# A change to a kernel

A Trainium2 kernel in raw Bass. Each change is traced through the code before it is run; then its result is given, and at the end why.

## The inputs

The reference program's inputs, by name, type and shape:

~~~text
L0_attn_x: float32 [4, 1024, 512]
L0_attn_norm1_w: float32 [512]
L0_attn_wq: float32 [512, 256]
L0_attn_wk: float32 [512, 256]
L0_attn_wv: float32 [512, 512]
L0_attn_w_ig: float32 [512, 8]
L0_attn_b_ig: float32 [8]
L0_attn_w_fg: float32 [512, 8]
L0_attn_b_fg: float32 [8]
L0_attn_w_og: float32 [512, 512]
L0_attn_mh_w: float32 [512]
L0_attn_w_out: float32 [512, 512]
L0_attn_norm2_w: float32 [512]
L0_attn_w_gate: float32 [512, 2048]
L0_attn_w_up: float32 [512, 2048]
L0_attn_w_down: float32 [2048, 512]
L0_ffn_lut: float32 [16]
L0_ffn_gate_idx: int32 [1376, 512]
L0_ffn_up_idx: int32 [1376, 512]
L0_ffn_down_idx: int32 [512, 1376]
~~~

## The kernel

This version passes the check below. Parts that the changes do not touch are left out, as marked.

~~~python
import concourse.bass as bass
from concourse import mybir
from contextlib import ExitStack
import numpy as np
P = 128
D = 512
KT = D // P
H = 8
DQ = 32
DV = 64
VS = DV + 1
G = 2
HG = H // G
BATCH, SEQ = 4, 1024
TOK = 512
NB = TOK // P
HALVES = SEQ // TOK
FF, INTER, LUT = 2048, 1376, 16
NF = -(-INTER // P)
NFP = 12
NM = FF // P
# ... lines 22 to 79 left out
    def __init__(self, sem, per_pass, names, credit=0, ahead=0):
        self.sem, self.per_pass, self.names, self.credit, self.ahead = sem, per_pass, names, credit, ahead
# ... lines 82 to 84 left out
        b, half = at
# ... lines 86 to 93 left out
    def __init__(self, sem, per_pass, names, early, credit=0):
# ... lines 95 to 103 left out
class Tiles:
    def __init__(self, sems, per_pass, done):
        self.gate = Steps(sems["pe_gate"], per_pass, ["done"], credit=done)
        self.up = Steps(sems["pe_up"], per_pass, ["done"], credit=2 + done)
        self.down = Steps(sems["pe_down"], per_pass, ["done"], credit=2 + done)
        self.tanh = Steps(sems["act_tanh"], per_pass, ["done"], credit=done)
        self.hid = Steps(sems["act_hid"], per_pass, ["hi"], credit=done)
        self.gated = Steps(sems["vec_gate"], per_pass, ["done"], credit=1 + done)
        self.hm = Steps(sems["vec_hm"], per_pass, ["done"], credit=1 + done)
        self.low = Steps(sems["pool_hid"], per_pass, ["lo"], credit=1 + done)
def program(nc, x, w_attn, w_gates, norm1, b_gates, mh_w, norm2, w_mlp, lut, idx, out):
# ... lines 115 to 117 left out
    with ctx:
        def sb(name, shape, dt=f32):
            return ctx.enter_context(nc.sbuf_tensor(name, shape, dt))
        def sem(name):
            return ctx.enter_context(nc.semaphore(name))
# ... lines 123 to 130 left out
        WQ = [sb(f"qk_w_{s}", [P, KT, D], f32r) for s in ("hi", "lo")]
        with nc.sbuf_tensor("look_w", [P, 16, D], f32) as look_w:
# ... lines 133 to 135 left out
        WVO = [sb(f"vo_w_{s}", [P, 2, KT, D], f32r) for s in ("hi", "lo")]
        WO = [sb(f"out_w_{s}", [P, KT, D], f32r) for s in ("hi", "lo")]
# ... lines 138 to 142 left out
        with nc.sbuf_tensor("first_rows", [P, 12, D], f32) as first_rows:
            pass
        W3 = sb("gud", [P, 2, 3, 2, D], f32r)
        XN = [sb(f"xn_{i}", [P, NB, D]) for i in range(2)]
        XH = [[sb(f"act{i}_{s}", [P, KT, TOK], f32r) for s in ("hi", "lo")] for i in range(2)]
        th = sb("th", [P, TOK])
        hm = sb("hm", [P, TOK])
# ... lines 150 to 155 stand in the diff
        va = sb("va", [P, NB * H * VS + P - VS])
        qbd = sb("qbd", [P, HG, P])
        ar = sb("ar", [P, HG, P])
# ... lines 159 to 173 left out
        tf = sb("tf", [P, NB, H])
        ef = sb("ef", [P, NB, H])
        st6 = sb("st6", [P, NB, 6])
# ... lines 177 to 182 stand in the diff
        rh = sb("rh", [P, H])
        ident = sb("ident", [P, P])
        maskd = sb("maskd", [P, P])
# ... lines 186 to 195 left out
        def og(half):
            return XN[1 - half]
        def rows(at):
            o = first_rows[:, 8:12, :] if here(at, SECOND) else XN[1 - at[1]]
# ... lines 200 to 217 left out
        xn_first = first_rows[:, 0:NB, :]
        ar2, ex2, ct2, qbd2 = [first_rows[:, NB + i, :].rearrange("p (h n) -> p h n", h=HG) for i in range(4)]
        rest = [look_w[:, i * NB:(i + 1) * NB, :] for i in range(4)]
# ... lines 221 to 226 left out
        ACC = [ctx.enter_context(nc.psum_tensor(f"acc{i}", [P, D], f32)) for i in range(NB)]
        GB = ctx.enter_context(nc.psum_tensor("gate_bank", [P, TOK], f32))
        UB = ctx.enter_context(nc.psum_tensor("up_bank", [P, TOK], f32))
# ... lines 230 to 235 left out
        ld_dn = [sem(f"ld_dn{i}") for i in range(2)]
# ... lines 237 to 270 left out
        vec_w = sem("vec_w")
# ... lines 272 to 290 left out
        act_qkT = Steps(sem("act_qkT"), NB, ["part", "done"])
        act_v = Steps(sem("act_v"), NB, ["done"])
        act_o = Steps(sem("act_o"), NB, ["done"])
# ... lines 294 to 299 stand in the diff
        vec_o = Steps(sem("vec_o"), NB, ["done"])
        vec_qkT = Steps(sem("vec_qkT"), NB, ["lo"], credit=-NB)
        vec_unit = Steps(sem("vec_unit"), UNITS, ["weights", "before", "heads", "update", "state"])
        vec_norm = Steps(sem("vec_norm"), NB, ["size", "floor", "inverse", "divided", "squares", "sums", "mean", "scaled", "gated"])
        vec_hoT = Steps(sem("vec_hoT"), NB, ["lo"])
        vec_x1 = Steps(sem("vec_x1"), NB, ["x1", "stats", "mv", "ms", "ms2"])
# ... lines 306 to 316 stand in the diff
        pool_norm = Steps(sem("pool_norm"), NB, ["root"])
        pool_x1 = Steps(sem("pool_x1"), NB, ["root"])
        pool_ln = Steps(sem("pool_ln"), 1, ["root", "root1"], ahead=1)
        vec_rest = Steps(sem("vec_rest"), 2 * NB, ["done"], credit=1 - BATCH * HALVES * 2 * NB)
# ... lines 321 to 331 left out
        GHO = Tiles(tile_sems, NF, BATCH * HALVES * (NM - NF))
        POOL_CONSTS = 9
        IDENT_DONE = 3
        FIRST, SECOND, TAIL = (0, 0), (0, 1), (BATCH, 0)
        def here(at, place):
            return isinstance(at[0], int) and at == place
        def previous(at):
            return at[0], at[1] - 1
# ... lines 340 to 375 left out
        def raw_part(m):
            return raw_mlp[:, (0, 2, 1, 3)[m % 4], 0:3 * D].rearrange("p (g n) -> p g n", g=3)
# ... lines 378 to 383 stand in the diff
        def pj_bank(at, n):
            return ACC[2 + n % 2] if here(at, SECOND) and n < 2 * NB else AB[n % 2]
        def chunk_stored(e, at, i):
            e.wait_ge(st_qk[i], at[0] * (HALVES * 32) + (at[1] * 32 + 32))
# ... lines 388 to 392 left out
        def stack_loaded(at, u):
            return at[0] * (HALVES * NB * 96) + ((at[1] - 1) * NB + u // 2 + 1) * 96
        def max_loaded(at, j):
            return at[0] * (HALVES * NB * 8) + (at[1] * NB // 2 + j // 2 + 1) * 16
        def raw_w(kind, k):
            return XN[1][:, k, :] if kind == 1 else raw_gu[:, k // 2, (k % 2) * D:(k % 2 + 1) * D]
        def w_part(s, kind):
            return WQ[s] if kind == 0 else WVO[s][:, kind - 1, :, :] if kind < 3 else WO[s]
        def loads(of, at, t):
            b, half = at
            if of is MLP:
                return b * (NM * 16) + ((half * NM + t) // 2 + 1) * 16
            done = BATCH * HALVES * (NM - NF) // 2
            return b * (NF * 16) + (done + (half * NF + t) // 2 + 1) * 16
        def slot(of, at, t):
            return (at[1] * (NM if of is MLP else NF) + t) % 2
        PRE = (0, -1)
        def tiles_left(e, steps, at):
            if not here(at, FIRST):
                e.wait_ge(steps.sem, steps.before(previous(at)))
        def wait(e, steps, at, k, name="done"):
            e.wait_ge(steps.sem, steps.of(at, k, name))
        block = ctx.enter_context(nc.Block())
        @block.sync
        def _(sp):
            sp.sem_inc(ld_x[0], 16)
            sp.sem_inc(st_w, 16)
            for i in range(NB):
                sp.sem_inc(st_qk[i], 32)
            for z in range(2):
                sp.sem_inc(st_out[z], 16)
                sp.sem_inc(ld_gu[z], 16 * NM // 2)
                sp.sem_inc(ld_dn[z], 16 * NM // 2)
            for i in (2, 3):
                sp.dma_start(XN[0][:, i, :], x[i * P:(i + 1) * P, :]).then_inc(ld_first[i], 16)
# ... lines 428 to 602 left out
            sp.dma_start(ghost_parts[NF - 1, pad:P, 4 * D:6 * D], va[pad:P, 0:2 * D]).then_inc(st_pad, 16)
            sp.wait_ge(ld_vo[0], 32 + 32 * HALVES * (BATCH - 1))
            sp.wait_ge(ld_vo[1], 32 * HALVES * (BATCH - 1))
            sp.wait_ge(st_xt, 32 * (BATCH * HALVES - 1))
            sp.wait_ge(st_x1, 16 * BATCH * HALVES)
            blocks = [(BATCH + n // HALVES, n % HALVES) for n in range(BATCH * HALVES)]
            for n, at in enumerate(blocks):
                half = at[1]
                for t in range(NF):
# ... lines 612 to 618 left out
                    if t in (1, 2) and n + 1 < len(blocks):
                        if t == 1 and n:
                            wait(sp, GHO.up, blocks[n - 1], NF - 1)
# ... lines 622 to 624 left out
                    if t == 3:
                        if n:
                            wait(sp, vec_out, blocks[n - 1], NB - 1)
                            sp.dma_start(rows_of(out, (n - 1) * TOK), rest[1 - half]).then_inc(st_out[1 - half], 16)
                        else:
                            wait(sp, vec_out, (BATCH, -1), NB - 1)
                            sp.dma_start(rows_of(mlp_rows, (BATCH * HALVES - 1) * TOK), XN[0][:]).then_inc(st_mlp[0], 16)
                    if t == 4:
                        sp.wait_ge(st_out[half], 16 * (n // 2 + 1))
                        sp.dma_start(rest[half], rows_of(x, n * TOK)).then_inc(ld_rest[0], 16)
                    if t == 5:
                        sp.wait_ge(vec_rest.sem, vec_rest.before(at))
                        sp.dma_start(rest[2], rows_of(x1_rows, n * TOK)).then_inc(ld_rest[1], 16)
                    if t == 6:
# ... lines 639 to 641 left out
                        sp.dma_start(rest[3], rows_of(mlp_rows, n * TOK)).then_inc(ld_rest[2], 16)
            last = blocks[-1]
            for i in range(NB):
                first = (BATCH * HALVES - 1) * TOK + i * P
                wait(sp, vec_out, last, i)
                sp.dma_start(out[first:first + P, :], rest[last[1]][:, i, :]).then_inc(st_out[last[1]], 16)
# ... lines 648 to 650 left out
        def _(pe):
            pe.sem_inc(pe_unit.sem, 1)
            pe.sem_inc(MLP.up.sem, 2)
            pe.sem_inc(MLP.down.sem, 2)
# ... lines 655 to 663 left out
            def toks(i):
                return slice(i * P, (i + 1) * P)
            def proj(at, n, begin=0, end=3 * KT):
                kind, i = n // NB, n % NB
                if begin:
# ... lines 669 to 675 stand in the diff
                    pass
                elif n < 2:
                    wait(pe, vec_xT, previous(at), NB - 2 + n, "lo")
                elif n < NB + 2:
                    wait(pe, act_qk, at, n - 2, "k")
                elif n < 2 * NB + 2:
                    wait(pe, act_v, at, n - 2 - NB)
                else:
# ... lines 684 to 689 stand in the diff
                    mm.then_inc((pe_qk, pe_v, pe_o)[kind].sem, 1)
            def transposes(dst, srcs, stage):
                for k, s in enumerate(srcs):
                    mm = pe.transpose(dst[:, k * P:(k + 1) * P], s, ident[:])
                mm.then_inc(stage.sem, 1)
            def q_k_T(at, i):
                wait(pe, act_qk, at, i, "k")
                if i:
                    wait(pe, act_qkT, at, i - 1, "done")
                    if not here(at, FIRST):
                        wait(pe, vec_qkT, at, i - 1, "lo")
# ... lines 701 to 704 left out
            def unit_1(at, u):
# ... lines 706 to 719 left out
                if u % 2 and u >= 3:
                    wait(pe, vec_hoT, at, u // 2 - 1, "lo")
# ... lines 722 to 743 left out
            def ho_T(at, i):
# ... lines 745 to 749 left out
                elif i < NB - 1:
                    wait(pe, vec_hoT, at, i - 1, "lo")
                else:
                    wait(pe, act_qkT, SECOND, NB - 1, "done")
                    wait(pe, vec_qkT, SECOND, NB - 1, "lo")
                f = hn[:, :, :].rearrange("p h d -> p (h d)")
                transposes(ho_bank(at, i), [f[:, k * P:(k + 1) * P] for k in range(KT)], pe_hoT)
            def out_proj(at, i):
                wait(pe, vec_hoT, at, NB - 1, "lo")
# ... lines 759 to 767 left out
                split((ACC[i] if here(at, FIRST) else AB[i % 2])[:], [pair(XH[at[1]], S_, k, toks(i)) for k in range(KT)],
                      [pair(WO, S_, k, S_) for k in range(KT)]).then_inc(pe_out.sem, 1)
            def h2_T(at, i):
# ... lines 771 to 774 left out
                    wait(pe, vec_x1, at, i + 2, "x1")
                else:
                    wait(pe, vec_h2S, at, i - 2, "scaled")
# ... lines 778 to 784 stand in the diff
                    if i >= 2:
                        wait(pe, vec_xT, at, i - 2, "lo")
                elif i < 2:
                    wait(pe, vec_h2S, at, i + 2, "scaled")
                else:
                    wait(pe, MLP.gated if i == 2 else MLP.hm, previous(at), NM - 1)
                transposes(xt_bank(at, i), [src[:, i, k * P:(k + 1) * P] for k in range(KT)], pe_xT)
            def gate(of, at, t, act, stage=None):
                z = slot(of, at, t)
                if of is MLP and here(at, FIRST):
                    pe.wait_ge(mlp_lo[0], t + 1)
                else:
                    pe.wait_ge(ld_gu[z], loads(of, at, t))
                if t == 0 and stage:
                    wait(pe, act_qkT, stage, NB - 1, "done")
                    wait(pe, vec_qkT, stage, NB - 1, "lo")
                else:
                    wait(pe, of.gated, at, t - 1)
                if t == 0:
                    if of is MLP:
                        wait(pe, vec_h2T, at, NB - 1, "lo")
                        if not stage:
                            wait(pe, vec_xT, at, NB - 1, "lo")
                    elif here(at, TAIL):
                        wait(pe, vec_xT, previous(at), NB - 1, "lo")
                    else:
                        n = (at[0] - BATCH) * HALVES + at[1]
                        pe.wait_ge(ld_xt[n % 2], 32 * ((n + 1) // 2))
                    pe.sem_inc(pe_passed, 1)
                split(GB[:], [(W3[:, z, 0, 0, toks(k)], W3[:, z, 0, 1, toks(k)]) for k in range(KT)],
                      [pair(act, S_, k, S_) for k in range(KT)]).then_inc(of.gate.sem, 1)
            def up(of, at, t, act, stage=None):
                z = slot(of, at, t)
                if t == 0 and stage:
                    wait(pe, vec_rows, stage, 0, "factors")
                else:
# ... lines 821 to 826 stand in the diff
                    pe.wait_ge(vec_out.sem, vec_out.before(at))
                    if here(at, FIRST):
                        wait(pe, vec_h2S, at, NB - 1, "scaled")
                if of is MLP and here(at, FIRST):
                    pe.wait_ge(mlp_lo[1], t + 1)
                else:
                    pe.wait_ge(ld_dn[z], loads(of, at, t))
                wait(pe, of.hid, at, t, "hi")
                for i in range(NB):
                    for n in range(2):
                        pe.matmul(ACC[i][:], HH[0][:, toks(i)], W3[:, z, 2, n, :], start=t == 0 and n == 0, stop=False)
                wait(pe, of.low, at, t, "lo")
                for i in range(NB):
                    mm = pe.matmul(ACC[i][:], HH[1][:, toks(i)], W3[:, z, 2, 0, :], start=False, stop=t == last)
                mm.then_inc(of.down.sem, 1)
# ... lines 842 to 853 stand in the diff
                wait(pe, act_gates, at, 0, "logits")
                pe.sem_inc(pe_passed, 1)
                for i in range(NB):
                    mm = pe.transpose(UB[:, i * 4 * H:(i + 1) * 4 * H], gts(at)[:, toks(i)], ident[0:4 * H, 0:4 * H])
                mm.then_inc(pe_gates.sem, 1)
            def gate_rows(at):
                wait(pe, act_gates, at, 0, "log")
                if here(at, SECOND):
                    wait(pe, vec_hoT, FIRST, NB - 2, "lo")
                pe.sem_inc(pe_passed, 1)
                for i in range(NB):
                    mm = pe.transpose(UB[0:40, toks(i)], gt[:, i, :], ident[:])
                mm.then_inc(pe_gates.sem, 1)
            def factors(at):
                wait(pe, act_gates, at, 0, "exps")
                wait(pe, vec_rows, at, 0, "a")
                pe.sem_inc(pe_passed, 1)
# ... lines 871 to 978 left out
            for b in range(1, BATCH):
                for half in range(HALVES):
# ... lines 981 to 984 left out
            for n in range(BATCH * HALVES):
                at = (BATCH + n // HALVES, n % HALVES)
                for t in range(NF):
                    gate(GHO, at, t, XH[at[1]])
                    up(GHO, at, t, XH[at[1]])
# ... lines 990 to 996 stand in the diff
                wait(act, pe_xT, at, i)
                if not here(at, PRE) and not here(at, FIRST):
                    wait(act, MLP.up, previous(at), NM - 1)
                act.activation(XH[1 - at[1] % 2][0][:, :, i * P:(i + 1) * P], xt_bank(at, i)[:].rearrange("p (k n) -> p k n", k=KT),
                               ACT.Copy).then_inc(act_xT.sem, 1)
            def tanh(of, at, t, stage=None):
# ... lines 1003 to 1005 left out
                act.wait_ge(of.hm.sem, of.hm.of(at, t, "done") - 1)
                act.activation(th[:], GB[:], ACT.Tanh, scale=0.5).then_inc(of.tanh.sem, 1)
            def hid(of, at, t):
# ... lines 1009 to 1014 stand in the diff
                act.wait_ge(ld_const, 16 * 4)
                act.wait_ge(ld_wg, 16)
                for k in range(KT):
                    act.activation(WG[:, k, 0, :], raw_dn[:, k * 2 * H:(k + 1) * 2 * H], ACT.Copy, scale=n1[:, k:k + 1])\
                        .then_inc(act_w, 1)
            def weights_hi(kind):
                for k in range(KT):
                    if kind == 1:
                        act.wait_ge(ld_wv[k // 2], 16)
                    else:
                        act.wait_ge(ld_wr[k // 2], (16, 0, 32, 48)[kind])
                    if kind < 3:
                        act.activation(w_part(0, kind)[:, k, :], raw_w(kind, k), ACT.Copy, scale=n1[:, k:k + 1]).then_inc(act_w, 1)
                    else:
                        act.activation(w_part(0, kind)[:, k, :], raw_w(kind, k), ACT.Copy).then_inc(act_w, 1)
            def mlp_hi_(m, part):
                z = m % 2
                act.wait_ge(ld_mlp[m % 4], 16 * (m // 4 + 1))
                if m >= 2:
                    act.wait_ge((st_gu, st_dn)[part][z], 16 * (m // 2))
                    wait(act, (MLP.up, MLP.down)[part], FIRST, m - 2)
                kinds = slice(2, 3) if part else slice(0, 2)
                act.activation(W3[:, z, kinds, 0, :], raw_part(m)[:, kinds, :], ACT.Copy).then_inc(mlp_hi[part], 1)
# ... lines 1038 to 1047 left out
            def look_step(at, n, what):
# ... lines 1049 to 1070 left out
                else:
# ... lines 1072 to 1075 left out
                    ins = act.activation(level_of(n, what), bit0(), ACT.Identity, bias=lt[:, 2 * what:2 * what + 1],
                                         scale=ld[:, what:what + 1])
                ins.then_inc(look_act, 1)
                if what == "z" and n + 1 < (LEFT if here(at, TAIL) else PER_PAIR):
                    if n:
                        act.wait_ge(look_act, in_act(at, n - 1, "m3"))
                        act.wait_ge(look_b0, count(at, PER_PAIR, n))
                        act.sem_inc(act_passed, 1)
                    load_idx(at, n + 1)
            def upper(at, n):
                act.wait_ge(look_vec, in_vec(at, n, STEPS_V))
                if n > span_of(look_kind(at))[0]:
                    pair_stored(act, at, n - 1)
                act.activation(pair[:, 0, :].bitcast(f32r), level_of(n, 2), ACT.Copy).then_inc(ghost_hi, 1)
# ... lines 1090 to 1098 stand in the diff
                wait(act, pe_gates, at, 0, "logits")
                if here(at, SECOND):
                    wait(act, vec_o, FIRST, NB - 1)
                act.activation(gts(at)[:, :], UB[0:4 * H, :], ACT.Copy).then_inc(act_gates.sem, 1)
            def gate_logs(at):
                wait(act, vec_rows, at, 0, "biased")
                act.activation(gt[:, :, 0:H], gn2[:, :, 0:H], ACT.Tanh, scale=1 / CAP).then_inc(act_gates.sem, 1)
                act.activation(tf[:, :, :], gn2[:, :, H:], ACT.Tanh, scale=1 / CAP).then_inc(act_gates.sem, 1)
                wait(act, act_gates, at, 0, "tanh_f")
                act.activation(ef[:, :, :], tf[:, :, :], ACT.Exp, scale=-CAP).then_inc(act_gates.sem, 1)
                wait(act, act_gates, at, 0, "exp")
                act.activation(gt[:, :, 32:40], ef[:, :, :], ACT.Ln, bias=1.0).then_inc(act_gates.sem, 1)
            def gate_rows(at):
                wait(act, pe_gates, at, 0, "rows")
                if here(at, FIRST):
                    act.wait_ge(vec_w, 3 * KT)
# ... lines 1115 to 1118 left out
                act.activation(rows(at)[1], UB[32:40, :], ACT.Copy).then_inc(act_gates.sem, 1)
            def exps(at):
# ... lines 1121 to 1123 left out
                act.activation(rwe[96:96 + H, :], rows(at)[2], ACT.Copy).then_inc(act_gates.sem, 1)
# ... lines 1125 to 1128 left out
            def load_max(at, j):
                if j == 0:
                    act.wait_ge(st_max, at[0] * (HALVES * 16) + (at[1] * 16 + 16))
# ... lines 1132 to 1135 left out
            def qk(at, i):
# ... lines 1137 to 1143 left out
                act.activation(qn(at, i), bank[:, 0:H * DQ], ACT.Copy, scale=R1[:, 1, i:i + 1]).then_inc(act_qk.sem, 1)
                act.activation(kn_(at)[:, i, :], bank[:, H * DQ:], ACT.Copy, scale=R1[:, 0, i:i + 1]).then_inc(act_qk.sem, 1)
            def qkT_(at, i):
                wait(act, pe_qkT, at, i)
                both = GB[:, :].rearrange("p (z g n) -> p z g n", z=2, g=G)
                if here(at, FIRST):
                    for z in range(2):
                        act.activation(qkT_first[:, z, :, i * P:(i + 1) * P], both[:, z], ACT.Copy).then_inc(act_qkT.sem, 1)
# ... lines 1152 to 1154 left out
                act.activation(part_rows(at, i)[0], GB[:], ACT.Copy).then_inc(act_qkT.sem, 1)
                act.activation(qT[:, :, i * P:(i + 1) * P], both[:, 0], ACT.Copy).then_inc(act_qkT.sem, 1)
            def store_qk(at, i):
                if here(at, FIRST):
                    return
                wait(act, vec_qkT, at, i, "lo")
# ... lines 1161 to 1163 left out
            def v(at, i):
# ... lines 1165 to 1167 left out
                act.activation(va_(at)[:, i * H * VS:(i + 1) * H * VS].rearrange("p (h d) -> p h d", h=H)[:, :, 0:DV],
                               pj_bank(at, NB + i)[:].rearrange("p (h d) -> p h d", h=H), ACT.Copy,
                               scale=r1[at[1]][:, 0, i:i + 1]).then_inc(act_v.sem, 1)
# ... lines 1171 to 1215 left out
            def qbd_(at, u):
# ... lines 1217 to 1220 left out
                for h in range(HG):
                    act.activation(pick(at, u, qbd, qbd2)[:, h, :], qkT_first[:, 0, g, j * P:(j + 1) * P], ACT.Copy,
                                   scale=bdm[:, h:h + 1]).then_inc(act_qbd.sem, 1)
            def unit(at, u):
# ... lines 1225 to 1233 left out
                for h in range(HG):
                    ins = act.activation(pick(at, u, ex, ex2)[:, h, :], mq[:, j % 2, g * HG + h, :], ACT.Exp,
                                         bias=rn[:, c + h:c + h + 1], scale=-1.0)
# ... lines 1237 to 1241 left out
            def units_first():
# ... lines 1243 to 1283 left out
                for i in range(NB):
# ... lines 1285 to 1287 left out
                    act.activation(XH[0][0][:, :, i * P:(i + 1) * P], ct[:, :, :] if i % 2 else qbd[:, :, :],
                                   ACT.Copy).then_inc(act_h2T.sem, 1)
# ... lines 1290 to 1294 left out
            def tiles(at):
                mb = previous(at)
                stage = None if here(at, TAIL) else at
                def h2_T(i):
                    wait(act, vec_h2S, at, i, "scaled")
                    wait(act, pe_out, at, i)
                    act.activation(XH[at[1]][0][:, :, i * P:(i + 1) * P], ct[:, :, :] if i % 2 else qbd[:, :, :],
                                   ACT.Copy).then_inc(act_h2T.sem, 1)
                for t in range(NM):
# ... lines 1304 to 1319 left out
                    if looks(at) and not stage:
                        if t == 0:
                            act.wait_ge(ld_vo[0], 32 + 32 * HALVES * (BATCH - 1))
                            act.wait_ge(ld_vo[1], 32 * HALVES * (BATCH - 1))
# ... lines 1324 to 1332 left out
                if stage:
                    for i in range(NB):
                        x_T(at, i)
                hid(MLP, mb, NM - 1)
# ... lines 1337 to 1339 left out
            for b in range(1, BATCH):
                for half in range(HALVES):
# ... lines 1342 to 1346 left out
            tiles(TAIL)
            for n in range(BATCH * HALVES):
# ... lines 1349 to 1355 stand in the diff
                dve.sem_inc(steps.sem, 1)
            def ln_stats(at, xs, par, loads):
                if not here(at, PRE):
                    dve.wait_ge(ld_x[par], loads)
                for i in range(NB):
                    if here(at, PRE):
                        dve.wait_ge(ld_first[i], 16)
                    dve.bn_stats(st6[:, i, :], xs[:, i, :]).then_inc(vec_ln.sem, 1)
                wait(dve, vec_ln, at, 0, f"stats{NB - 1}")
                dve.sem_inc(vec_passed, 1)
                for i in range(NB):
                    dve.bn_aggr(mv[:, i, :], st6[:, i, :]).then_inc(vec_ln.sem, 1)
# ... lines 1368 to 1383 stand in the diff
            def gates_lo():
                for k in range(KT):
                    dve.wait_ge(act_w, k + 1)
                    dve.scalar_tensor_tensor(WG[:, k, 1, :], raw_dn[:, k * 2 * H:(k + 1) * 2 * H], n1[:, k:k + 1],
                                             WG[:, k, 0, :].bitcast(f32), ALU.mult, ALU.subtract).then_inc(vec_w, 1)
            def weights_lo(kind, ks=range(KT)):
                for k in ks:
                    dve.wait_ge(act_w, (kind + 1) * KT + k + 1)
                    dve.scalar_tensor_tensor(w_part(1, kind)[:, k, :], raw_w(kind, k), n1[:, k:k + 1],
# ... lines 1393 to 1412 stand in the diff
            def const(ins):
                nonlocal n
                n += 1
                ins.then_inc(vec_const, 1)
            const(dve.tensor_reduce(bdm[:], ident[:].rearrange("p (h d) -> p h d", h=HG), AX.X, ALU.add))
            const(dve.tensor_copy(rep[:, :, :], ident[0:H, 0:H].unsqueeze(2).to_broadcast([H, H, DQ])))
            const(dve.tensor_scalar(mhb[:], mhb[:], 0.5, None, ALU.mult))
            const(dve.tensor_tensor(ld[:], lt[:, 1::2], lt[:, 0::2], ALU.subtract))
            weights_lo(1)
# ... lines 1422 to 1435 left out
            def choose(at, n, q):
# ... lines 1437 to 1441 left out
                dve.sem_inc(vec_passed, 1)
                dve.copy_predicated(level_of(n, lower), mask_of(n, k).bitcast(i32), level_of(n, upper)).then_inc(look_vec, 1)
            def gated(of, at, t):
                wait(dve, of.tanh, at, t)
                dve.scalar_tensor_tensor(th[:], th[:], 1.0, GB[:], ALU.add, ALU.mult).then_inc(of.gated.sem, 1)
            def product(of, at, t):
                wait(dve, of.up, at, t)
                wait(dve, of.gated, at, t)
                dve.wait_ge(of.low.sem, of.low.of(at, t, "lo") - 1)
                dve.scalar_tensor_tensor(hm[:], th[:], 0.5, UB[:], ALU.mult, ALU.mult).then_inc(of.hm.sem, 1)
            def x1_(at, i):
# ... lines 1453 to 1458 left out
                wait(dve, vec_x1, at, i, "stats")
                dve.sem_inc(vec_passed, 1)
                dve.bn_aggr(mv[:, i, :], st6[:, i, :]).then_inc(vec_x1.sem, 1)
                wait(dve, vec_x1, at, i, "mv")
                dve.scalar_tensor_tensor(ve[:, i:i + 1], mv[:, i, 0:1], mv[:, i, 0:1], mv[:, i, 1:2],
                                         ALU.mult, ALU.add).then_inc(vec_x1.sem, 1)
                wait(dve, vec_x1, at, i, "ms")
                dve.tensor_scalar(ve[:, i:i + 1], ve[:, i:i + 1], EPS_RMS, None, ALU.add).then_inc(vec_x1.sem, 1)
            def h2_(at, i):
                wait(dve, pool_x1, at, i, "root")
                if i == 3 and not here(at, FIRST):
                    wait(dve, pe_h2T, at, 0)
                dve.tensor_scalar((h2_rows0 if here(at, FIRST) else h2_rows)[i], XN[at[1]][:, i, :], rs[:, i:i + 1], None,
                                  ALU.mult).then_inc(vec_h2.sem, 1)
            def h2_scale(at, i):
                wait(dve, pe_h2T, at, i)
                if i >= 2:
                    wait(dve, act_h2T, at, i - 2, "hi")
                    wait(dve, vec_h2T, at, i - 2, "lo")
                dst = ct if i % 2 else qbd
                src = ACC[i] if here(at, FIRST) else AB[i % 2]
                dve.tensor_tensor(dst[:, :, :], src[:].rearrange("p (k n) -> p k n", k=KT),
                                  n2[:].unsqueeze(2).to_broadcast([P, KT, P]), ALU.mult).then_inc(vec_h2S.sem, 1)
# ... lines 1482 to 1525 left out
            def gate_factors(at):
# ... lines 1527 to 1534 left out
                row(at, "bound", dve.tensor_tensor(rw[64:64 + H, :], g_, mx[:, 1:], ALU.subtract))
# ... lines 1536 to 1539 left out
            def open_gate(at, i):
# ... lines 1541 to 1546 left out
                dve.scalar_tensor_tensor(og(at[1])[:, i, :], to[i % 2][:], 1.0, mhb[:], ALU.add, ALU.mult)\
                    .then_inc(vec_o.sem, 1)
            def qkT_lo(at, i):
                wait(dve, act_qkT, at, i, "done")
                high, low = part_rows(at, i)
                dve.tensor_tensor(low, GB[:], high.bitcast(f32), ALU.subtract).then_inc(vec_qkT.sem, 1)
# ... lines 1553 to 1560 stand in the diff
                    qkT_lo(at, 1)
                    dve.wait_ge(st_mlp[1 - at[1]], at[0] * 16)
                gate_sum(at)
# ... lines 1564 to 1569 left out
                if here(at, FIRST):
                    x_T(FIRST, 0)
                    x_T(FIRST, 1)
                row_factors(at)
                if here(at, FIRST):
                    x_T(FIRST, 2)
                    x_T(FIRST, 3)
# ... lines 1577 to 1584 left out
            def weights(at, u):
# ... lines 1586 to 1590 left out
                dve.tensor_tensor(pick(at, u, ct, ct2)[:, :, :],
                                  pick(at, u, B, ACC[1])[:].rearrange("p (h n) -> p h n", h=HG),
                                  pick(at, u, ex, ex2)[:, :, :], ALU.mult).then_inc(vec_unit.sem, 1)
            def unit_2(at, u):
# ... lines 1595 to 1598 left out
                dve.tensor_tensor(tt[:, :, :], pick(at, u, B, ACC[1])[:, 0:HG * VS].rearrange("p (h n) -> p h n", h=HG),
                                  factor(j, 0, g * HG, HG, VS), ALU.mult).then_inc(vec_unit.sem, 1)
                wait(dve, vec_unit, at, u, "before")
                dve.tensor_tensor(hr[:, g * HG:(g + 1) * HG, :],
                                  pick(at, u, A, ACC[0])[:].rearrange("p (h n) -> p h n", h=HG)[:, :, 0:VS],
                                  tt[:, :, :], ALU.add).then_inc(vec_unit.sem, 1)
            def unit_3(at, u):
# ... lines 1606 to 1609 left out
                dve.scalar_tensor_tensor(kvc[:, g, :], kvc[:, g, :], rn[:, c:c + 1], pick(at, u, A, ACC[0])[:, 0:VS],
                                         ALU.mult, ALU.add).then_inc(vec_unit.sem, 1)
                wait(dve, vec_unit, at, u, "update")
                dve.tensor_tensor(kv[:, g, :, :], kvc[:, g, :].unsqueeze(1).to_broadcast([P, HG, VS]),
                                  bdm[:].unsqueeze(2).to_broadcast([P, HG, VS]), ALU.mult).then_inc(vec_unit.sem, 1)
# ... lines 1615 to 1695 left out
            def tiles(at):
# ... lines 1697 to 1701 left out
                for t in range(NM):
# ... lines 1703 to 1723 left out
                    if not stage and t == 0:
                        dve.wait_ge(ld_vo[0], 32 + 32 * HALVES * (BATCH - 1))
                        dve.wait_ge(ld_vo[1], 32 * HALVES * (BATCH - 1))
# ... lines 1727 to 1750 left out
                    if looks(at) and t >= (UNITS if stage else 0):
                        look_up(at, steps_taken(look_kind(at), t))
                    if stage:
# ... lines 1754 to 1762 stand in the diff
                    x_T(at, i)
                wait(dve, MLP.down, mb, NM - 1)
                dve.wait_ge(st_x1, b * (16 * HALVES) + (16 * half + 16))
                for i in range(NB):
                    dve.tensor_copy(XN[half][:, i, :], ACC[i][:]).then_inc(vec_out.sem, 1)
            def add_ghosts(at):
                half = at[1] % 2
                wait(dve, GHO.down, at, NF - 1)
                wait(dve, vec_rest, at, 2 * NB - 1)
                for i in range(NB):
                    dve.tensor_tensor(rest[half][:, i, :], rest[half][:, i, :], ACC[i][:], ALU.add).then_inc(vec_out.sem, 1)
            ln_stats(FIRST, xn_first, 1, 16)
# ... lines 1775 to 1777 left out
            for b in range(1, BATCH):
                for half in range(HALVES):
# ... lines 1780 to 1784 left out
            for n in range(BATCH * HALVES):
                at = (BATCH + n // HALVES, n % HALVES)
                half = at[1]
                for t in range(NF):
                    gated(GHO, at, t)
                    product(GHO, at, t)
                    if t == 0 and n == 0:
                        wait(dve, MLP.down, (BATCH, -1), NM - 1)
                        for i in range(NB):
                            dve.tensor_copy(XN[0][:, i, :], ACC[i][:]).then_inc(vec_out.sem, 1)
                    elif t == 0:
                        add_ghosts(previous(at))
                    if t in (8, 9):
                        if t == 8:
                            for z in range(3):
                                dve.wait_ge(ld_rest[z], 16 * (n + 1))
                        for i in range(NB):
                            if t == 9:
# ... lines 1803 to 1809 stand in the diff
            def const(ins):
                nonlocal done
                done += 1
# ... lines 1813 to 1825 left out
            def root(dst, src, n, stage):
                pool.tensor_tensor(dst, src, half_pow[:, 0:n], ALU.pow).then_inc(stage.sem, 1)
            def ln_root(at):
                wait(pool, vec_ln, at, 0, "ve")
                root(rs[:], ve[:], NB, pool_ln)
            def ln_root1(at, par):
                wait(pool, vec_ln, at, 0, "ve1")
# ... lines 1833 to 1837 left out
            pool.sem_inc(MLP.low.sem, 1)
            def out_weights_lo():
                for z in range(2):
                    pool.wait_ge(act_w, 4 * KT + 2 * z + 2)
                    pool.tensor_tensor(WO[1][:, 2 * z:2 * z + 2, :].rearrange("p k n -> p (k n)"), raw_gu[:, z, :],
                                       WO[0][:, 2 * z:2 * z + 2, :].rearrange("p k n -> p (k n)").bitcast(f32),
                                       ALU.subtract).then_inc(pool_w, 1)
            def mlp_lo_(m, part):
                z = m % 2
                pool.wait_ge(mlp_hi[part], m + 1)
                for g in (2,) if part else (0, 1):
                    ins = pool.tensor_tensor(W3[:, z, g, 1, :], raw_part(m)[:, g, :], W3[:, z, g, 0, :].bitcast(f32),
                                             ALU.subtract)
                ins.then_inc(mlp_lo[part], 1)
            def lower(at, n):
                pool.wait_ge(ghost_hi, count(at, PER_PAIR, n + 1))
                pool.tensor_tensor(pair[:, 1, :].bitcast(f32r), level_of(n, 2), pair[:, 0, :], ALU.subtract)\
                    .then_inc(ghost_lo, 1)
            def x1_root(at, i):
                wait(pool, vec_x1, at, i, "ms2")
                root(rs[:, i:i + 1], ve[:, i:i + 1], 1, pool_x1)
# ... lines 1859 to 1864 stand in the diff
                                   ALU.add).then_inc(pool_mq.sem, 1)
            def vw_(at, u):
                j, g = u // G, u % G
# ... lines 1868 to 1875 left out
                pool.tensor_tensor(vw[:, u % 2, :, :], va_(at)[:, c:c + HG * VS].rearrange("p (h n) -> p h n", h=HG),
                                   rn[:, f:f + HG].unsqueeze(2).to_broadcast([P, HG, VS]), ALU.mult)\
                    .then_inc(pool_vw.sem, 1)
            def norm_root(at, j):
                wait(pool, vec_norm, at, j, "mean")
                root(rh[:], sm[:], H, pool_norm)
# ... lines 1882 to 1906 left out
            def tiles(at):
# ... lines 1908 to 1943 left out
                hid(MLP, mb, NM - 1)
            units_first()
            tiles(SECOND)
            for b in range(1, BATCH):
                for half in range(HALVES):
                    tiles((b, half))
            wait(pool, pe_unit, (BATCH, -1), UNITS - 1, "state")
# ... lines 1951 to 1958 stand in the diff
           L0_attn_w_down, L0_ffn_lut, L0_ffn_gate_idx, L0_ffn_up_idx, L0_ffn_down_idx):
    import concourse.bacc as bacc
# ... lines 1961 to 1996 left out
~~~

## The check

Each version is built for the chip and then run in the instruction-level simulator with its race detector on. The run must end, and the outputs must be finite and agree with the reference within bounds. A version can fail by a data race, a semaphore race, a deadlock, NaN or inf, wrong values, a read of memory that it has not written, or a refusal by the build. The simulator fills memory that was never written with NaN and refuses most reads of bytes that still belong to an earlier tile. The race detector takes semaphore waits and drains, with what follows from them, as order. Queue order serves between TensorE's matmuls and transposes, except in the row-tile case below; on another engine it does not order a compute instruction's write after an earlier compute instruction's read, whatever the distance. It also counts as data races, when nothing orders them, two engines on one PSUM bank and 32-partition quadrant, reads included; two matmuls from different row tiles of one tiling mode into one bank and quadrant; and two Pool instructions in which different Q7 cores both read or both write the same 16 partitions, the cores being counted from each operand's start partition. A wait on an engine's compute instruction covers its earlier compute instructions. Most reads of SBUF or PSUM bytes last written under another tensor's name are refused, padding included.

## Change 1, to the kernel above

~~~diff
--- before.py
+++ after.py
@@ -150,6 +150,7 @@
         with nc.sbuf_tensor("kn_first", [P, NB, H * DQ], f32) as kn_first:
             pass
         HH = [sb(f"hidden_{s}", [P, TOK], f32r) for s in ("hi", "lo")]
+        HL = [XH[0][s][:, 0, :] for s in range(2)]
         qT = sb("qT", [P, G, TOK])
         stack = sb("stack", [P, 2, 2, HG * P], f32r)
         kn = sb("kn", [P, NB, H * DQ])
@@ -177,6 +178,7 @@
         mv = sb("mv", [P, NB, 2])
         ve = sb("ve", [P, NB])
         rs = sb("rs", [P, NB])
+        shift = sb("shift", [P, NB // 2])
         r1 = [sb(f"r1_{i}", [P, 3, NB]) for i in range(2)]
         nm = sb("nm", [P, H])
         sm = sb("sm", [P, H])
@@ -294,6 +296,8 @@
         act_unit = Steps(sem("act_unit"), UNITS, ["exp"])
         act_hoT = Steps(sem("act_hoT"), NB, ["hi"])
         act_h2T = Steps(sem("act_h2T"), NB, ["hi"])
+        act_xn = sem("act_xn")
+        vec_shift = sem("vec_shift")
         act_xT = Steps(sem("act_xT"), NB, ["hi"], ahead=NB)
         ROWS = ["natural", "summed", "scaled", "biased", "m0", "g0", "cum", "a", "max", "inter", "keys", "bound", "carry", "factors"]
         vec_rows = Steps(sem("vec_rows"), 1, ROWS)
@@ -306,11 +310,12 @@
         vec_h2 = Steps(sem("vec_h2"), NB, ["done"])
         vec_h2S = Steps(sem("vec_h2S"), NB, ["scaled"])
         vec_h2T = Steps(sem("vec_h2T"), NB, ["lo"], credit=1)
-        LN = [f"stats{i}" for i in range(NB)] + [f"mv{i}" for i in range(NB)] + ["ve", "r2", "vr", "ve1"] \
-            + [f"xn{i}" for i in range(NB)] + ["r1q", "r1h"]
+        LN = [f"stats{i}" for i in range(NB)] + [f"mv{i}" for i in range(NB)] + ["ve"] \
+            + [f"xn{i}" for i in range(NB)] + ["r2", "vr", "ve1", "r1q", "r1h"]
         vec_ln = Steps(sem("vec_ln"), 1, LN, ahead=1)
         vec_xT = Steps(sem("vec_xT"), NB, ["lo"], ahead=NB)
         vec_out = Steps(sem("vec_out"), NB, ["done"], credit=1)
+        pe_last = sem("pe_last")
         pool_mq = Steps(sem("pool_mq"), NB, ["done"])
         act_qbd = Steps(sem("act_qbd"), UNITS, ["h0", "h1", "h2", "h3"])
         pool_vw = Steps(sem("pool_vw"), UNITS, ["done"])
@@ -378,6 +383,8 @@
         def pick(at, u, even, odd):
             return odd if here(at, FIRST) and u % 2 else even
         def xt_bank(at, i):
+            if here(at, PRE):
+                return ACC[i]
             return ACC[2 + i % 2] if here(at, FIRST) else (B, A, GB, UB)[i]
         def ho_bank(at, i):
             return B if not here(at, FIRST) else UB if i < NB - 1 else GB
@@ -669,7 +676,8 @@
                     pass
                 elif i == 0:
                     if here(at, FIRST):
-                        pe.wait_ge(vec_w, (kind + 2) * KT)
+                        if kind:
+                            pe.wait_ge(vec_w, (kind + 2) * KT)
                     elif kind and looks(at):
                         pe.wait_ge(ld_vo[kind - 1], at[0] * 64 + (32 * at[1] - 32))
                 if begin:
@@ -684,6 +692,8 @@
                     wait(pe, act_o, at, n - 2 - 2 * NB)
                 for c in range(begin, end):
                     k, (a, w) = c // 3, ((0, 0), (0, 1), (1, 0))[c % 3]
+                    if here(at, FIRST) and n == 0 and c % 3 == 0:
+                        pe.wait_ge(vec_w, KT + k + 1)
                     mm = pe.matmul(pj_bank(at, n)[:], XH[at[1]][a][:, k, toks(i)], w_part(w, kind)[:, k, :],
                                    start=c == 0, stop=c == 3 * KT - 1)
                 if end == 3 * KT:
@@ -778,7 +788,13 @@
                 f = (h2_rows0 if here(at, FIRST) else h2_rows)[i]
                 transposes(ACC[i] if here(at, FIRST) else AB[i % 2], [f[:, k * P:(k + 1) * P] for k in range(KT)], pe_h2T)
             def x_T(at, i, src):
-                wait(pe, vec_ln, at, 0, f"xn{i}")
+                if here(at, PRE):
+                    if i % 2:
+                        pe.wait_ge(act_xn, i // 2 + 1)
+                    else:
+                        wait(pe, vec_ln, at, 0, f"xn{i // 2}")
+                else:
+                    wait(pe, vec_ln, at, 0, f"xn{i}")
                 if here(at, PRE):
                     pass
                 elif here(at, FIRST):
@@ -821,6 +837,15 @@
                     wait(pe, of.hm, at, t - 1)
                 split(UB[:], [(W3[:, z, 1, 0, toks(k)], W3[:, z, 1, 1, toks(k)]) for k in range(KT)],
                       [pair(act, S_, k, S_) for k in range(KT)]).then_inc(of.up.sem, 1)
+            def down_last(at):
+                z = slot(GHO, at, NF - 1)
+                pe.wait_ge(ld_dn[z], loads(GHO, at, NF - 1))
+                wait(pe, GHO.hid, at, NF - 1, "hi")
+                wait(pe, GHO.low, at, NF - 1, "lo")
+                for i in range(NB):
+                    for n in range(2):
+                        pe.matmul(ACC[i][:], HL[0][:, toks(i)], W3[:, z, 2, n, :], start=False, stop=False)
+                    pe.matmul(ACC[i][:], HL[1][:, toks(i)], W3[:, z, 2, 0, :], start=False, stop=True).then_inc(pe_last, 1)
             def down(of, at, t, last):
                 z = slot(of, at, t)
                 if t == 0:
@@ -842,12 +867,18 @@
             def gates(at):
                 if here(at, FIRST):
                     pe.wait_ge(vec_w, KT)
-                wait(pe, vec_xT, previous(at), NB - 1, "lo")
+                if here(at, FIRST):
+                    wait(pe, act_xT, PRE, NB - 1, "hi")
+                else:
+                    wait(pe, vec_xT, previous(at), NB - 1, "lo")
                 tiles_left(pe, MLP.hm, at)
                 if here(at, SECOND):
                     wait(pe, vec_rows, FIRST, 0, "factors")
                 for k in range(KT):
                     pe.matmul(UB[0:4 * H, :], WG[:, k, :, :], XH[at[1]][0][:, k, :], start=k == 0, stop=False)
+                if here(at, FIRST):
+                    wait(pe, vec_xT, PRE, NB - 1, "lo")
+                for k in range(KT):
                     mm = pe.matmul(UB[0:2 * H, :], WG[:, k, 0, :], XH[at[1]][1][:, k, :], start=False, stop=k == KT - 1)
                 mm.then_inc(pe_gates.sem, 1)
             def natural(at):
@@ -990,7 +1021,7 @@
                     of, place, k = behind
                     down(of, place, k, NM - 1 if of is MLP else NF - 1)
                     behind = (GHO, at, t)
-            down(GHO, at, NF - 1, NF - 1)
+            down_last(at)
         @block.scalar
         def _(act):
             def x_T(at, i):
@@ -1009,6 +1040,9 @@
                 wait(act, of.hm, at, t)
                 act.wait_ge(of.down.sem, of.down.of(at, t, "done") - 1)
                 act.activation(HH[0][:], hm[:], ACT.Copy).then_inc(of.hid.sem, 1)
+            def hid_last(at):
+                wait(act, GHO.hm, at, NF - 1)
+                act.activation(HL[0], hm[:], ACT.Copy).then_inc(GHO.hid.sem, 1)
             def load_idx(at, n):
                 act.dma_start(ix[:, n % 2, :], part_of(idx, at, n, D)).then_inc(ld_idx[n % 2], 16)
             def gates_hi():
@@ -1090,9 +1124,13 @@
             for i in (0, 1):
                 act.dma_start(XN[0][:, i, :], x[i * P:(i + 1) * P, :]).then_inc(ld_first[i], 16)
             gates_hi()
-            weights_hi(0)
+            act.wait_ge(vec_shift, 1)
+            for i in (1, 3):
+                act.activation(XN[0][:, i, :], XN[0][:, i, :], ACT.Identity, bias=shift[:, i // 2:i // 2 + 1],
+                               scale=rs[:, i:i + 1]).then_inc(act_xn, 1)
             for i in range(NB):
                 x_T(PRE, i)
+            weights_hi(0)
             weights_hi(1)
             act.wait_ge(vec_const, 4)
             def logits(at):
@@ -1349,7 +1387,10 @@
                 at = (BATCH + n // HALVES, n % HALVES)
                 for t in range(NF):
                     tanh(GHO, at, t)
-                    hid(GHO, at, t)
+                    if n == BATCH * HALVES - 1 and t == NF - 1:
+                        hid_last(at)
+                    else:
+                        hid(GHO, at, t)
         @block.vector
         def _(dve):
             for steps in (vec_out, vec_h2T, vec_rest, MLP.hm, MLP.gated):
@@ -1368,16 +1409,23 @@
                 wait(dve, vec_ln, at, 0, f"mv{NB - 1}")
                 dve.tensor_scalar(ve[:], mv[:, :, 1], EPS_LN, None, ALU.add).then_inc(vec_ln.sem, 1)
             def ln_square(at):
-                wait(dve, pool_ln, at, 0, "root")
                 dve.tensor_tensor(ve[:], rs[:], rs[:], ALU.mult).then_inc(vec_ln.sem, 1)
                 wait(dve, vec_ln, at, 0, "r2")
                 dve.tensor_tensor(ve[:], ve[:], mv[:, :, 1], ALU.mult).then_inc(vec_ln.sem, 1)
                 wait(dve, vec_ln, at, 0, "vr")
                 dve.tensor_scalar(ve[:], ve[:], EPS_RMS, None, ALU.add).then_inc(vec_ln.sem, 1)
-            def ln_apply(at, xs, par):
-                for i in range(NB):
+            def ln_apply(at, xs):
+                wait(dve, pool_ln, at, 0, "root")
+                if here(at, PRE):
+                    dve.scalar_tensor_tensor(shift[:], mv[:, 1::2, 0], -1.0, rs[:, 1::2], ALU.mult, ALU.mult)\
+                        .then_inc(vec_shift, 1)
+                for i in range(0, NB, 2 if here(at, PRE) else 1):
                     dve.tensor_scalar(xs[:, i, :], xs[:, i, :], mv[:, i, 0:1], rs[:, i:i + 1], ALU.subtract, ALU.mult)\
                         .then_inc(vec_ln.sem, 1)
+                if here(at, PRE):
+                    wait(dve, vec_ln, at, 0, "xn1")
+                    dve.sem_inc(vec_ln.sem, 2)
+            def ln_scales(at, par):
                 wait(dve, pool_ln, at, 0, "root1")
                 dve.tensor_scalar(r1[par][:, 1, :], r1[par][:, 0, :], QSCALE, None, ALU.mult).then_inc(vec_ln.sem, 1)
                 dve.tensor_scalar(r1[par][:, 2, :], r1[par][:, 0, :], 0.5, None, ALU.mult).then_inc(vec_ln.sem, 1)
@@ -1393,20 +1441,17 @@
                                              w_part(0, kind)[:, k, :].bitcast(f32), ALU.mult, ALU.subtract).then_inc(vec_w, 1)
             ln_stats(PRE, XN[0], 0, 16)
             dve.wait_ge(ld_const, 16 * 4)
+            ln_apply(PRE, XN[0])
             gates_lo()
             ln_square(PRE)
-            ln_apply(PRE, XN[0], 0)
             def x_T(at, i):
                 wait(dve, act_xT, at, i, "hi")
                 dve.tensor_tensor(XH[1 - at[1] % 2][1][:, :, i * P:(i + 1) * P], xt_bank(at, i)[:].rearrange("p (k n) -> p k n", k=KT),
                                   XH[1 - at[1] % 2][0][:, :, i * P:(i + 1) * P].bitcast(f32), ALU.subtract).then_inc(vec_xT.sem, 1)
-            x_T(PRE, 0)
-            weights_lo(0, [0])
-            x_T(PRE, 1)
-            weights_lo(0, [1])
-            x_T(PRE, 2)
-            x_T(PRE, 3)
-            weights_lo(0, [2, 3])
+            for i in range(NB):
+                x_T(PRE, i)
+            weights_lo(0)
+            ln_scales(PRE, 0)
             dve.wait_ge(pool_const, POOL_CONSTS)
             dve.wait_ge(ld_mh, 16)
             n = 0
@@ -1553,8 +1598,9 @@
             def front(at):
                 gate_sums(at)
                 if here(at, FIRST):
+                    ln_apply(FIRST, xn_first)
                     ln_square(FIRST)
-                    ln_apply(FIRST, xn_first, 1)
+                    ln_scales(FIRST, 1)
                     weights_lo(2)
                 else:
                     qkT_lo(at, 0)
@@ -1754,9 +1800,10 @@
                         if t == 11:
                             ln_stats(at, XN[1 - half], 1 - half, b * 16 + (16 + 16 * half))
                         if t == 12:
+                            ln_apply(at, XN[1 - half])
                             ln_square(at)
                         if t == 13:
-                            ln_apply(at, XN[1 - half], 1 - half)
+                            ln_scales(at, 1 - half)
                 if not stage:
                     return
                 for i in range(NB):
@@ -1803,7 +1850,10 @@
                                 wait(dve, vec_rest, at, i)
                             dve.tensor_tensor(rest[half][:, i, :], rest[half][:, i, :], rest[t - 6][:, i, :], ALU.add)\
                                 .then_inc(vec_rest.sem, 1)
-            add_ghosts(at)
+            wait(dve, vec_rest, at, 2 * NB - 1)
+            for i in range(NB):
+                dve.wait_ge(pe_last, i + 1)
+                dve.tensor_tensor(rest[half][:, i, :], rest[half][:, i, :], ACC[i][:], ALU.add).then_inc(vec_out.sem, 1)
         @block.gpsimd
         def _(pool):
             done = 0
@@ -1859,6 +1909,9 @@
             def hid(of, at, t):
                 wait(pool, of.hid, at, t, "hi")
                 pool.tensor_tensor(HH[1][:], hm[:], HH[0][:].bitcast(f32), ALU.subtract).then_inc(of.low.sem, 1)
+            def hid_last(at):
+                wait(pool, GHO.hid, at, NF - 1, "hi")
+                pool.tensor_tensor(HL[1], hm[:], HL[0].bitcast(f32), ALU.subtract).then_inc(GHO.low.sem, 1)
             def mq_(at, j):
                 pool.wait_ge(ld_max[j % 2], max_loaded(at, j))
                 pool.tensor_tensor(mq[:, j % 2, :, :], mq[:, j % 2, :, :], maskd[:].unsqueeze(1).to_broadcast([P, H, P]),
@@ -1951,8 +2004,12 @@
             pool.memset(va[:, 0:2 * D], 0.0).then_inc(pool_pad, 1)
             tiles(TAIL)
             for n in range(BATCH * HALVES):
+                at = (BATCH + n // HALVES, n % HALVES)
                 for t in range(NF):
-                    hid(GHO, (BATCH + n // HALVES, n % HALVES), t)
+                    if n == BATCH * HALVES - 1 and t == NF - 1:
+                        hid_last(at)
+                    else:
+                        hid(GHO, at, t)
 _INS = ["x", "w_attn", "w_gates", "norm1", "b_gates", "mh_w", "norm2", "w_mlp", "lut", "idx"]
 def kernel(L0_attn_x, L0_attn_norm1_w, L0_attn_wq, L0_attn_wk, L0_attn_wv, L0_attn_w_ig, L0_attn_b_ig, L0_attn_w_fg,
            L0_attn_b_fg, L0_attn_w_og, L0_attn_mh_w, L0_attn_w_out, L0_attn_norm2_w, L0_attn_w_gate, L0_attn_w_up,
~~~

### Trace

1. The hunks in order.
 - HL names `XH[0][s][:, 0, :]`, shape [128, 512], for both halves.
 - `shift` is [128, 2].
 - `act_xn`, `vec_shift` and `pe_last` are new semaphores.
 - The LN list puts xn0 to xn3 before r2, vr, ve1.
 - `xt_bank` sends PRE to ACC[i] instead of B, A, GB, UB.
 - `proj` at FIRST waits on `vec_w` per k for kind 0.
 - PE `x_T` waits on `act_xn` for odd i at PRE.
 - `down_last` replaces the last `down`.
 - `gates` does the hi matmuls first, then waits and does the lo ones.
 - ACT normalises rows 1 and 3, runs `x_T(PRE)` before `weights_hi(0)`, and gets `hid_last`.
 - DVE splits LN into apply, square and scales, in new places. The final `add_ghosts` is inlined per bank.
 - Pool gets its own `hid_last`.

2. LN numbering. The old list holds 4+4+4+4+2 = 18 names, the new one 4+4+1+4+5 = 18, so the pass length is unchanged. For an ordinary block the emission order is stats (1-4), mv (5-8), ve 9, xn 10-13, r2 14, vr 15, ve1 16, r1q 17, r1h 18. The callers issue `ln_apply`, `ln_square`, `ln_scales` in that order at FIRST and at t = 12, 12, 13. Numbers and code agree.

3. PRE counts. The loop `range(0, NB, 2)` gives two tensor_scalars, for i = 0 (value 10) and i = 2 (value 11). Then `wait(dve, vec_ln, at, 0, "xn1")` and `dve.sem_inc(vec_ln.sem, 2)` make 13. Could the sequencer's increment run ahead of an engine one? The wait for 11 stands before it, and r2 is issued afterwards as 14. PE waits for xn0 at i = 0 and xn1 at i = 2 (`i // 2`), which are exactly the rows finished. No other increment can meet those values.

4. Odd rows on ACT. `shift` = (mv[:, 1::2, 0] * -1.0) * rs[:, 1::2], three operands of [128, 2]. ACT computes rs*x + shift = (x - mean)*rs, with column 0 for i = 1 and column 1 for i = 3. The skill's ScalarE page gives func(scale*in + bias) with per-partition pointers, so the operands are legal and the value is right.
 Who orders the in-place write? `act.wait_ge(vec_shift, 1)` follows the bn_stats reads on DVE, which themselves waited on `ld_first[i]`. It also follows the DVE wait on pool "root", so rs is written. mv is complete through `wait mv3`. PE waits on `act_xn` at 1 for i = 1 and 2 for i = 3. Closed.

5. Can rs, mv or ve be overwritten while still in use? Pool's next rs write is the FIRST root, which waits for the FIRST "ve". DVE issues that after `x_T(PRE, 3)`, which waits on `act_xT`; a wait on an ACT instruction covers the two normalisations before it. `ln_square` dropped its own root wait, yet writes ve, which pool's root reads. At all three call sites `ln_apply`, which begins with `wait(dve, pool_ln, at, 0, "root")`, stands before it on the same engine. Pool's root1 read of ve is followed by the root1 wait in `ln_scales` before DVE reaches the next ve write. The next mv write comes after a wait on a later DVE count, covering the reads.

6. Deadlock in the prologue. ACT: DMA issue, `gates_hi`, wait `vec_shift`, two normalisations, `x_T(PRE)`, `weights_hi(0)`. DVE: stats, the `ld_const` wait, apply (needs pool root), `gates_lo` (needs `act_w` 1 to 4, issued before ACT's wait), square, `x_T`, `weights_lo(0)`, scales. PE transposes need xn0, act_xn 1, xn1, act_xn 2. No edge returns. `act_w` order stays gates, kind 0, kind 1; `vec_w` stays 4, then 5 to 8. Pool's constants and the PE prologue are left out.

7. ACC for PRE. PE writes ACC[i], ACT copies it after `pe_xT`, DVE subtracts after `act_xT` i. DVE on ACC[0] beside ACT on ACC[1] is two banks. Next writer: FIRST's `x_T` writes ACC[2] for i = 0 after only FIRST xn0; DVE emits that after its own `x_T(PRE)` reads, which cover ACT's. PE's `gates(FIRST)` also waits for all of `vec_xT` PRE. Later ACC users printed include units, SECOND's projections, output and MLP. The exact PE order is left out, but the data dependence through projections runs through these waits.

8. `gates`. At FIRST, `vec_w` 4 covers WG hi and lo; `act_xT` NB-1 hi covers XH[0][0] (PRE writes XH[1 - (-1)%2] = XH[0]). The hi matmuls write UB, and PRE no longer uses UB, so DVE's reads of ACC are apart from it. Before the lo matmuls comes `wait(pe, vec_xT, PRE, NB - 1, "lo")`. Start is set only at hi k = 0, and the lo outputs on partitions 0 to 15 accumulate onto bits already set. The sum is the same in another order. For other blocks the wait stays in front.

9. `proj` at FIRST, n = 0: c = 0 waits `vec_w` 5, c = 3 waits 6, c = 6 waits 7, c = 9 waits 8; `weights_lo(0)` reaches 8. Each covers the hi part, since DVE waited on `act_w`. Does the lo activation (c = 2) still get covered? `vec_w` 5 now comes after all four `x_T(PRE)` on DVE. Tiles n = 1 to 3 come behind on PE's queue with all weights ready. Kinds 1 and 2 keep their wait.

10. HL reuse. The last block is (7, 1): gate and up read XH[1]. XH[0] was read by (7, 0). `hid_last` on ACT waits `GHO.hm` of t = 10, which waited on the last `up`, issued behind every gate and up of block 6; that wait covers them, and those matmuls waited on the load of XH[0]. The next-block load is guarded by `n + 1 < len(blocks)`, so nothing refills it. Pool waits for hi, then writes HL[1]. The bytes stay under the XH names; dtype f32r matches HH.

11. `down_last`. The slot is (11 + 10) % 2 = 1, as `down` gives. It waits for the load, hi and low. Three matmuls per bank, start False, join the open groups. `GHO.down` loses its last increment: printed waiters are `hid` for a later tile (none) and the last `add_ghosts`, now replaced. The Trainium skill states that matmuls complete in program order, so `pe_last` i+1 means ACC[i] is complete while PE writes ACC[i+1], another bank. DVE still waits for `vec_rest` and increments `vec_out` four times, as SP expects.

12. XN[1 - half] is now normalised at t = 12 instead of 13. The t = 11 bn_stats feed it through ve and root. Pool's placement of root is left out, but the old t = 12 also waited for root, so no new wait appears earlier. Space grows by a few bytes and three semaphores; no total can be formed.

13. Weighing: no fault was found. The riskiest new access is ACT writing `hm` into XH[0], closed by `wait(act, GHO.hm, at, NF - 1)`. Next is PRE's use of ACC, closed by the `vec_xT` wait in `gates` and by DVE's order. What remains is the unprinted prologue of PE and Pool. The forecast is a pass.

Verdict before the run: it passes the check (chance of passing: 85 in 100).

### Result

The version passed the check. It also gave the right result on a Trainium2 chip.

## Why change 1 passed

A near version failed with a data race:

~~~text
PsumBankConflict: PSUM bank conflict (core 0): PE WRITE(up_bank) and the earlier DVE READ(up_bank) both use PSUM bank 5, partitions 0-31, and nothing orders them: the earlier instruction is DVE instruction #23 and engine PE is only synchronized with DVE instructions through #16.
Prior Instruction I-18903 : DVE TensorTensor wait:S[act_xT]>=4 out=[dt.float32r@act0_lo_set+384:[[2048, 128], [512, 4], [1, 128]]] in=[dt.float32@up_bank_set:[[512, 128], [1, 512]], dt.float32@act0_hi_set+384:[[2048, 128], [512, 4], [1, 128]]] op=AluOpType.subtract  update:S[vec_xT]++1
[cut]
~~~

From that version to this one:

~~~diff
--- before.py
+++ after.py
@@ -384,4 +384,6 @@
             return odd if here(at, FIRST) and u % 2 else even
         def xt_bank(at, i):
+            if here(at, PRE):
+                return ACC[i]
             return ACC[2 + i % 2] if here(at, FIRST) else (B, A, GB, UB)[i]
         def ho_bank(at, i):
@@ -866,5 +868,8 @@
                 if here(at, FIRST):
                     pe.wait_ge(vec_w, KT)
-                wait(pe, act_xT, previous(at), NB - 1, "hi")
+                if here(at, FIRST):
+                    wait(pe, act_xT, PRE, NB - 1, "hi")
+                else:
+                    wait(pe, vec_xT, previous(at), NB - 1, "lo")
                 tiles_left(pe, MLP.hm, at)
                 if here(at, SECOND):
@@ -872,5 +877,6 @@
                 for k in range(KT):
                     pe.matmul(UB[0:4 * H, :], WG[:, k, :, :], XH[at[1]][0][:, k, :], start=k == 0, stop=False)
-                wait(pe, vec_xT, previous(at), NB - 1, "lo")
+                if here(at, FIRST):
+                    wait(pe, vec_xT, PRE, NB - 1, "lo")
                 for k in range(KT):
                     mm = pe.matmul(UB[0:2 * H, :], WG[:, k, 0, :], XH[at[1]][1][:, k, :], start=False, stop=k == KT - 1)
~~~

At the first `gates`, PE starts the hi matmuls into `UB` after `wait(pe, act_xT, PRE, NB - 1, "hi")`, that is, when ACT has finished its copies. DVE may still be subtracting at that point. This is safe because `xt_bank` now returns `ACC[i]` at PRE, so DVE's late reads are in other banks. The lo matmuls read `XH[0][1]`, which DVE writes, and come only after `wait(pe, vec_xT, PRE, NB - 1, "lo")`.

The near version lacked the PRE branch, so tile 3 of PRE lay in `UB`: `(B, A, GB, UB)[i]`. The message names DVE's read of `up_bank`, waiting on `act_xT` >= 4 and writing `act0_lo_set+384`. That is `x_T(PRE, 3)`. The PE instruction's own line is cut; it is likely the first hi matmul of `gates(FIRST)`, since the only wait on that transposition ahead of it was on `act_xT`.

Later blocks still use `UB` for tile 3. There the fix restores `wait(pe, vec_xT, previous(at), NB - 1, "lo")` ahead of the matmuls.

The deciding rule comes from the message and the check: two engines on one PSUM bank and partition quadrant need an order, reads included. The PSUM page of the Trainium skill says the chip raises an error for such a collision.

The trace in hindsight. Step 8 decided it: "PRE no longer uses UB" and the lo matmuls behind `vec_xT` are the real protection, and step 7 adds the new banks. Step 13 ranked the write into `XH[0]` as riskiest, while the near version's run shows the `UB` bank was where it broke. Steps 6, 7 and 12 rested partly on left-out lines (the PE and Pool prologue, the PE order, the place of Pool's root). The pass settles these for the simulator, and the right result on the chip is a separate run that agrees.

To carry over. When a matmul's wait is weakened from the last reader's semaphore to an earlier engine's so that it may start sooner, check that its output bank is not one that the remaining reader still reads, in every block the wait serves.
